# A change to a kernel

A Trainium2 kernel in raw Bass. Each change is traced through the code before it is run; then its result is given, and at the end why.

## The inputs

From the reference program:

~~~python
kernel_name = 'mk_decoder_postln_d1_seqx_r2_c735e5'
~~~

The reference program's inputs, by name, type and shape:

~~~text
x: float32 [16, 224, 512]
ctx_1024: float32 [16, 750, 512]
L0_attn_Wq: float32 [32, 32]
L0_attn_Wk: float32 [32, 32]
L0_attn_Wv: float32 [32, 32]
L0_attn_Wu: float32 [512, 512]
L0_attn_bu: float32 [512]
L0_xattn_Wq: float32 [512, 512]
L0_xattn_bq: float32 [512]
L0_xattn_Wk: float32 [512, 512]
L0_xattn_bk: float32 [512]
L0_xattn_Wv: float32 [512, 512]
L0_xattn_bv: float32 [512]
L0_ffn_wf: float32 [512, 512]
L0_ffn_uf: float32 [512, 512]
L0_ffn_bf: float32 [512]
L0_ffn_wi: float32 [512, 512]
L0_ffn_ui: float32 [512, 512]
L0_ffn_bi: float32 [512]
L0_ffn_wc: float32 [512, 512]
L0_ffn_uc: float32 [512, 512]
L0_ffn_bc: float32 [512]
L0_ffn_wo: float32 [512, 512]
L0_ffn_uo: float32 [512, 512]
L0_ffn_bo: float32 [512]
L0_ffn_in_c: float32 [512]
~~~

## The kernel

This version passes the check below. Parts that the changes do not touch are left out, as marked.

~~~python
from contextlib import ExitStack
import numpy as np
import concourse.bass as bass
from concourse import mybir
F32 = mybir.dt.float32
F32R = mybir.dt.float32r
BF16 = mybir.dt.bfloat16
ALU = mybir.AluOpType
ACT = mybir.ActivationFunctionType
AX = mybir.AxisListType
B, T, D = 16, 224, 512
H, C = 16, 32
TC = 2
R = T // TC
KC = D // 128
TX = 750
XC, XR = 6, 125
XH = TX // 2
G = 4
NG = H // G
NEG = -1.0e30
EPS = 1e-5
def wait(eng, sem, value):
    if not (isinstance(value, int) and value <= 0):
        eng.wait_ge(sem, value)
def within(n, end):
    return not isinstance(n, int) or 0 <= n < end
def self_attention(nc, io, x1):
    with ExitStack() as ctx:
        def sb(name, shape, dt=F32):
            return ctx.enter_context(nc.sbuf_tensor("a_" + name, shape, dt))
        def sem(name):
            return ctx.enter_context(nc.semaphore("a_" + name))
        identity = sb("identity", [128, 128])
        identity_b = sb("identity_b", [R, R], BF16)
        mask = sb("mask", [R, G, R], BF16)
        wq3 = sb("wq3", [C, 3, C])
        wk3 = sb("wk3", [C, 3, C])
        a_f = sb("a_f", [3 * C, 3 * C])
        a_stack = sb("a_stack", [3 * C, 3 * C], F32R)
        wv_diag = sb("wv_diag", [128, 128])
# ... lines 42 to 48 stand in the diff
        v_hi = sb("v_hi", [R, 2, TC, 128], F32R)
        v_lo = sb("v_lo", [R, 2, TC, 128], F32R)
        zs = sb("zs", [3 * C, 2, G, T], F32R)
        nmax = sb("nmax", [R, 2, TC, G])
        rsum = sb("rsum", [R, 2, TC, G])
        rinv = sb("rinv", [R, 2, TC, G])
        p0 = sb("p0", [R, 2, G, R])
        p1 = sb("p1", [R, 2, G, T])
        pt0_hi = sb("pt0_hi", [R, 2, G, T], F32R)
# ... lines 58 to 67 stand in the diff
        veps = sb("veps", [R, TC, 1])
        mhalf = sb("mhalf", [R, TC, 1])
        rstd = sb("rstd", [R, TC, 1])
        xn = sb("xn", [R, TC, D])
        ps_s = ctx.enter_context(nc.psum_tensor("a_ps_s", [128, 3, 512], F32))
        ps_t = ctx.enter_context(nc.psum_tensor("a_ps_t", [128, 3, 512], F32))
        ps_y = ctx.enter_context(nc.psum_tensor("a_ps_y", [128, 2, 512], F32))
        const_ready = sem("const_ready")
        w_in = sem("w_in")
        diag_in = sem("diag_in")
        bu_in = sem("bu_in")
        prep_id = sem("prep_id")
        prep_mm = sem("prep_mm")
        prep_act = sem("prep_act")
        prep_dve = sem("prep_dve")
        xs_in = [sem(f"xs_in{i}") for i in range(NG)]
        v_in = [sem(f"v_in{i}") for i in range(NG)]
        res_in = sem("res_in")
# ... lines 86 to 91 left out
        zl_done = sem("zl_done")
# ... lines 93 to 97 left out
        t_done = sem("t_done")
        pth_done = sem("pth_done")
        ptl_done = sem("ptl_done")
        pv_done = sem("pv_done")
# ... lines 102 to 108 stand in the diff
        veps_done = sem("veps_done")
        rstd_done = sem("rstd_done")
        xn_done = sem("xn_done")
        stored = sem("stored")
        STEPS = B * NG
        block = ctx.enter_context(nc.Block())
        @block.sync
        def _(sp):
# ... lines 117 to 120 left out
            sp.wait_ge(const_ready, 1)
            for g in range(G):
                sp.dma_start(wv_diag[C * g:C * g + C, C * g:C * g + C], io["wv"]).then_inc(diag_in, 16)
            sp.dma_start(bu_all[:], io["bu"].rearrange("(a d) -> a d", a=1).to_broadcast((R, D))).then_inc(bu_in, 16)
            def loads(b, g):
                n = NG * b + g
                wait(sp, xl_done, n - 3)
                for j in range(3):
                    sp.dma_start(xs_raw[C * j:C * j + C, g, :, :],
                                 io["xt"][b, :, G * g:G * g + G, :]).then_inc(xs_in[g], 16)
                if g >= 2:
# ... lines 132 to 147 stand in the diff
                sp.dma_start(x1[b].rearrange("(c p) d -> p c d", p=R), xn[:]).then_inc(stored, 16)
            for b in range(3):
                for g in range(NG):
                    loads(b, g)
            with sp.Fori(3, B) as b:
                for g in range(NG):
# ... lines 154 to 159 stand in the diff
            sp.wait_ge(stored, 16 * B)
        @block.tensor
        def _(pe):
            pe.wait_ge(const_ready, 5)
            pe.wait_ge(w_in, 7 * 16)
            pe.wait_ge(diag_in, 4 * 16)
            pe.matmul(ps_y[0:3 * C, 0, 0:3 * C], wq3[:, :, :], wk3[:, :, :], start=True, stop=True).then_inc(prep_mm, 1)
            for k in range(KC):
                if k >= 2:
                    pe.wait_ge(prep_dve, k)
                pe.matmul(ps_s[:, k % 2, :], wv_diag[:], wu_raw[:, k, :], start=True, stop=True).then_inc(prep_mm, 1)
            def z(n, g):
                if not within(n, STEPS):
                    return
                wait(pe, xl_done, n + 1)
                for half in range(2):
                    wait(pe, zl_done, 2 * (n - 1) + half + 1)
                    wait(pe, yl_done, 2 * (n - 5) + half + 1)
                    pe.matmul(ps_y[0:3 * C, half, 0:2 * T], a_stack[:], xs[:, g, 2 * half:2 * half + 2, :],
                              start=True, stop=True).then_inc(z_done, 1)
            def s(n, g):
                if not within(n, STEPS):
                    return
                wait(pe, zl_done, 2 * (n + 1))
# ... lines 184 to 197 left out
            def t(n, g):
                if not within(n, STEPS):
                    return
                wait(pe, norm_done, 2 * (n + 1))
                for half in range(2):
                    wait(pe, ptl_done, 3 * (n - 1) + half + 1)
                    for h in (2 * half, 2 * half + 1):
                        at = (h % 2) * T
                        pe.transpose(ps_t[0:R, half, at:at + R], p0[:, g % 2, h, :], identity[0:R, 0:R])
                        mm = pe.transpose(ps_t[0:R, half, at + R:at + T], p1[:, g % 2, h, 0:R], identity[0:R, 0:R])
                    mm.then_inc(t_done, 1)
                wait(pe, ptl_done, 3 * n)
                for h in range(G):
                    mm = pe.transpose(ps_t[0:R, 2, h * R:h * R + R], p1[:, g % 2, h, R:T], identity[0:R, 0:R])
                mm.then_inc(t_done, 1)
            def pv(n, g, b):
                if not within(n, STEPS):
                    return
                wait(pe, ptl_done, 3 * (n + 1))
                wait(pe, vl_done, n + 1)
                last_z = min(n + 4, STEPS - 1) if isinstance(n, int) else n + 4
# ... lines 219 to 226 stand in the diff
                                  start=(i == 0), stop=False, skip_group_check=True)
                        later = ps_y[:, half, 0:2 * T].rearrange("p (h t) -> p h t", h=2)[:, :, R:T]
# ... lines 229 to 266 stand in the diff
            act.activation(a_f[:], ps_y[0:3 * C, 0, 0:3 * C], ACT.Copy, scale=float(D) ** -0.5).then_inc(prep_act, 1)
            act.wait_ge(prep_act, 1)
            act.activation(a_stack[:], a_f[:], ACT.Copy).then_inc(prep_act, 1)
# ... lines 270 to 275 stand in the diff
                wait(act, t_done, 3 * (n - 1))
                for bank in banks:
                    wait(act, max_done, 3 * n + bank + 1)
                    c = 0 if bank == 0 else 1
                    for h in range(G) if bank == 0 else (2 * bank - 2, 2 * bank - 1):
                        src = ps_s[0:R, 0, h * R:h * R + R] if c == 0 else ps_s[0:R, bank, (h % 2) * T:(h % 2) * T + T]
                        e = act.activation((p1 if c else p0)[:, g % 2, h, :], src, ACT.Exp, bias=nmax[:, g % 2, c, h:h + 1],
                                           accum_out=rsum[:, g % 2, c, h:h + 1])
                    e.then_inc(exp_done, 1)
            def pth(n, g):
                if not within(n, STEPS):
                    return
                wait(act, pv_done, 2 * (n - 1))
                for half in range(2):
                    wait(act, t_done, 3 * n + half + 1)
# ... lines 291 to 305 stand in the diff
                    return
                wait(act, s_done, 3 * (n - 1))
                for half in range(2):
                    wait(act, z_done, 2 * n + half + 1)
# ... lines 310 to 332 stand in the diff
            dve.tensor_tensor(a_stack[2 * C:3 * C, :], a_f[2 * C:3 * C, :], a_stack[2 * C:3 * C, :], ALU.subtract).then_inc(prep_dve, 1)
# ... lines 334 to 339 stand in the diff
                wait(dve, xs_in[g], 48 * (b + 1))
                wait(dve, s_done, 3 * (n - 3))
                dve.tensor_copy(xs[:, g, :, :], xs_raw[:, g, :, :]).then_inc(xh_done, 1)
            def vh(n, g, b):
                if not within(n, STEPS):
# ... lines 345 to 348 left out
            def smax(n, g, banks):
                if not within(n, STEPS):
# ... lines 351 to 359 left out
            def inverse(n, g):
                if not within(n, STEPS):
# ... lines 362 to 365 left out
            def ptl(n, g, banks):
                if not within(n, STEPS):
                    return
                for bank in banks:
                    wait(dve, pth_done, 3 * n + bank + 1)
                    if bank < 2:
                        hi, lo = (pt[:, g % 2, 2 * bank:2 * bank + 2, :] for pt in (pt0_hi, pt0_lo))
                        src = ps_t[0:R, bank, 0:2 * T]
                    else:
# ... lines 375 to 387 stand in the diff
                    return
                for half in range(2):
# ... lines 390 to 402 stand in the diff
                for c in range(TC):
                    wait(dve, r_done, TC * b + c + 1)
                    dve.bn_stats(stats[:, c, :], r[:, c, :]).then_inc(stats_done, 1)
                for c in range(TC):
                    dve.wait_ge(prep_act, 1)
                    wait(dve, stats_done, TC * b + c + 1)
                    dve.bn_aggr(mv[:, c, :], stats[:, c, :]).then_inc(mv_done, 1)
                wait(dve, mv_done, TC * (b + 1))
                dve.tensor_scalar(veps[:, :, 0], mv[:, :, 1], EPS, None, ALU.add).then_inc(veps_done, 1)
            def norm(b):
# ... lines 413 to 416 left out
                for c in range(TC):
                    dve.tensor_scalar(xn[:, c, :], r[:, c, :], mv[:, c, 0:1], rstd[:, c, :], ALU.subtract, ALU.mult)\
                       .then_inc(xn_done, 1)
            xh(0, 0, 0)
            xh(1, 1, 0)
# ... lines 422 to 428 stand in the diff
                    smax(n, g, (0,))
                    ptl(n - 2, (g - 2) % NG, (0,))
                    smax(n, g, (1, 2))
# ... lines 432 to 452 stand in the diff
            pool.memset(wv_diag[:], 0.0).then_inc(const_ready, 1)
            pool.memset(identity[:], 1.0).then_inc(const_ready, 1)
            pool.memset(mask[:], 0.0).then_inc(const_ready, 1)
            pool.memset(mhalf[:], -0.5).then_inc(const_ready, 1)
            pool.wait_ge(const_ready, 4)
            pool.affine_select(out=identity[:], in_=identity[:], compare_op=ALU.is_equal, fill=0.0, base=0,
                               pattern=[[-1, 128]], channel_multiplier=1).then_inc(prep_id, 1)
            pool.affine_select(out=mask[:], in_=mask[:], compare_op=ALU.is_ge, fill=NEG, base=0,
# ... lines 461 to 467 stand in the diff
                wait(pool, xh_done, n + 1)
                wait(pool, norm_done, 2 * (n - 3))
                wait(pool, vl_done, n - 5)
                low = xs[C:2 * C, g, :, :]
                pool.tensor_tensor(low, xs_raw[C:2 * C, g, :, :], low, ALU.subtract).then_inc(xl_done, 1)
            def vl(n, g):
                if not within(n, STEPS):
                    return
                wait(pool, vh_done, n + 1)
                wait(pool, xl_done, min(n + 6, STEPS) if isinstance(n, int) else n + 6)
                wait(pool, pv_done, 2 * (n - 1))
                pool.tensor_tensor(v_lo[:, g % 2, :, :], v_raw[:, g, :, :], v_hi[:, g % 2, :, :], ALU.subtract)\
                    .then_inc(vl_done, 1)
            def normalise(n, g):
                if not within(n, STEPS):
                    return
                wait(pool, rinv_done, n + 1)
                wait(pool, xl_done, min(n + 4, STEPS) if isinstance(n, int) else n + 4)
# ... lines 486 to 499 stand in the diff
                wait(pool, veps_done, b + 1)
                wait(pool, xn_done, TC * b)
                pool.tensor_tensor(rstd[:], veps[:], mhalf[:], ALU.pow).then_inc(rstd_done, 1)
                wait(pool, rstd_done, b + 1)
            xl(0, 0)
            xl(1, 1)
            xl(2, 2)
            def steps(b):
# ... lines 508 to 519 stand in the diff
                steps(b)
            steps(B - 1)
            steps(B)
            power(B - 1)
def split_weights(nc, name, plan):
    with ExitStack() as ctx:
# ... lines 526 to 531 left out
        def _(sp):
            for i, (dram, _, _) in enumerate(plan):
# ... lines 534 to 536 left out
        def _(act):
            for i, (_, hi, _) in enumerate(plan):
                act.wait_ge(landed[i % 2], 16 * (i // 2 + 1))
                act.activation(hi[:], raw[i % 2][:], ACT.Copy).then_inc(rounded, 1)
        @block.vector
        def _(dve):
            for i, (_, hi, lo) in enumerate(plan):
                dve.wait_ge(rounded, i + 1)
                dve.tensor_tensor(lo[:], raw[i % 2][:], hi[:], ALU.subtract).then_inc(split, 1)
def cross_attention(nc, io, x1, x2):
    with ExitStack() as ctx:
        def sb(name, shape, dt=F32):
            return ctx.enter_context(nc.sbuf_tensor("x_" + name, shape, dt))
        def sem(name):
            return ctx.enter_context(nc.semaphore("x_" + name))
        identity = sb("identity", [128, 128])
# ... lines 553 to 562 left out
        weight_products(nc, io, identity, m_hi, m_lo, zbias, kbias, qk_bias, bv_all, mhalf)
# ... lines 564 to 594 left out
        ps_s = ctx.enter_context(nc.psum_tensor("x_ps_s", [128, 4, 512], F32))
        ps_g = ctx.enter_context(nc.psum_tensor("x_ps_g", [128, 2, 512], F32))
        ps_h = ctx.enter_context(nc.psum_tensor("x_ps_h", [128, 2, 512], F32))
# ... lines 598 to 627 left out
        r_done = sem("r_done")
# ... lines 629 to 632 left out
        xn_done = sem("xn_done")
# ... lines 634 to 638 left out
        def _(sp):
# ... lines 640 to 648 left out
            def store(b):
                sp.wait_ge(xn_done, TC * (b + 1))
# ... lines 651 to 653 left out
            with sp.Fori(2, B) as b:
# ... lines 655 to 660 left out
        def _(pe):
            pe.wait_ge(pad_done, 2)
            def x1_turn(b):
                wait(pe, x1_in, 16 * (b + 1))
                wait(pe, otl_done, b - 1)
                for k in range(KC):
                    for c in range(TC):
                        mm = pe.transpose(ps_g[:, k // 2, (k % 2) * T + c * R:(k % 2) * T + c * R + R],
                                          x1_raw[:, c, 128 * k:128 * k + 128], identity[0:R, 0:R])
                mm.then_inc(x1t_done, 1)
            def p_turn(b):
                wait(pe, exp_done, TC * (b + 1))
                for j in range(XC):
                    for c in range(TC):
                        mm = pe.transpose(ps_s[0:XR, j // 2, (j % 2) * T + c * R:(j % 2) * T + c * R + R],
                                          p[:, c, XR * j:XR * j + XR], identity[0:R, 0:R])
                mm.then_inc(pt_done, 1)
            def zt(b):
                wait(pe, x1tl_done, b + 1)
                wait(pe, r_done, TC * (b - 1))
                for ck in range(KC):
                    i = 0
                    for m, x in ((m_hi, x1t_hi), (m_lo, x1t_hi), (m_hi, x1t_lo)):
                        for k in range(KC):
                            mm = pe.matmul(pair(ps_h, ck), m[:, k, 128 * ck:128 * ck + 128], x[:, k, :],
                                           start=(i == 0), stop=(i == 3 * KC - 1))
                            i += 1
                mm.then_inc(zt_done, 1)
            def ot(b):
                wait(pe, ptl_done, b + 1)
                wait(pe, cxl_done, XC * (b + 1))
                wait(pe, x1tl_done, min(b + 2, B) if isinstance(b, int) else b + 2)
                for dk in range(KC):
                    i = 0
                    for v, q in ((cx_hi, pt_hi), (cx_lo, pt_hi), (cx_hi, pt_lo)):
                        for j in range(XC):
                            mm = pe.matmul(pair(ps_g, dk), v[:, j, 128 * dk:128 * dk + 128], q[:, j, :],
                                           start=(i == 0), stop=(i == 3 * XC - 1))
                            i += 1
                mm.then_inc(ot_done, 1)
            def s(b):
# ... lines 702 to 704 left out
                for c in range(TC):
                    i = 0
                    for z, x in ((zt_hi, ct_hi), (zt_hi, ct_lo), (zt_lo, ct_hi)):
                        for k in range(KC):
                            for half in range(2):
                                mm = pe.matmul(ps_s[0:R, 2 * c + half, 0:XH + 1], z[:, k, c * R:c * R + R],
                                               x[:, k, half * XH:half * XH + XH + 1], start=(i == 0), stop=(i == 3 * KC - 1))
                            i += 1
                    mm.then_inc(s_done, 1)
            def out(b):
                wait(pe, otl_done, b + 1)
                wait(pe, ztl_done, min(b + 2, B) if isinstance(b, int) else b + 2)
                for c in range(TC):
                    i = 0
                    for y, w in ((ot_hi, wv_hi), (ot_hi, wv_lo), (ot_lo, wv_hi)):
                        for k in range(KC):
                            mm = pe.matmul(ps_h[0:R, c, :], y[:, k, c * R:c * R + R], w[:, k, :],
                                           start=(i == 0), stop=(i == 3 * KC - 1))
                            i += 1
                mm.then_inc(out_done, 1)
# ... lines 725 to 738 left out
            with pe.Fori(1, B) as b:
# ... lines 740 to 742 left out
        def _(act):
            def x1th(b):
                wait(act, x1t_done, b + 1)
                wait(act, zt_done, b)
                act.activation(x1t_hi[:, 0:2, :], ps_g[:, 0, 0:2 * T], ACT.Copy)
                act.activation(x1t_hi[:, 2:4, :], ps_g[:, 1, 0:2 * T], ACT.Copy).then_inc(x1th_done, 1)
            def cth(b):
                wait(act, ct_in, 16 * (b + 1))
                wait(act, s_done, TC * b)
                for k in range(KC):
                    act.activation(ct_hi[:, k, 0:TX], ct_raw[:, k, :], ACT.Copy).then_inc(cth_done, 1)
            def pth(b):
                wait(act, pt_done, b + 1)
                wait(act, ot_done, b)
                for j in range(XC // 2):
                    a = act.activation(pt_hi[:, 2 * j:2 * j + 2, :], ps_s[0:XR, j, 0:2 * T], ACT.Copy)
# ... lines 759 to 765 left out
            def oth(b):
                wait(act, ot_done, b + 1)
                wait(act, out_done, b)
                act.activation(ot_hi[:, 0:2, :], ps_g[:, 0, 0:2 * T], ACT.Copy)
                act.activation(ot_hi[:, 2:4, :], ps_g[:, 1, 0:2 * T], ACT.Copy).then_inc(oth_done, 1)
            def cxh(b):
                wait(act, cx_in, 16 * (b + 1))
                wait(act, ot_done, b)
                for j in range(XC):
                    act.activation(cx_hi[:, j, :], cx_raw[:, j, :], ACT.Copy).then_inc(cxh_done, 1)
            def exp(b):
                wait(act, pt_done, b)
                wait(act, rinv_done, b)
                for c in range(TC):
                    wait(act, shift_done, TC * b + c + 1)
                    act.activation(p[:, c, :].rearrange("p (a t) -> p a t", a=2), ps_s[0:R, 2 * c:2 * c + 2, 0:XH],
                                   ACT.Exp, bias=shift[:, c:c + 1], accum_out=rsum[:, c:c + 1]).then_inc(exp_done, 1)
            def step(b):
# ... lines 784 to 792 left out
                if within(b, B):
                    cxh(b)
                    exp(b)
            step(0)
            with act.Fori(1, B) as b:
# ... lines 798 to 800 left out
        def _(dve):
            def x1tl(b):
                wait(dve, x1th_done, b + 1)
                dve.tensor_tensor(x1t_lo[:, 0:2, :], ps_g[:, 0, 0:2 * T], x1t_hi[:, 0:2, :], ALU.subtract)
                dve.tensor_tensor(x1t_lo[:, 2:4, :], ps_g[:, 1, 0:2 * T], x1t_hi[:, 2:4, :], ALU.subtract).then_inc(x1tl_done, 1)
            def row_bias(b):
                for c in range(TC):
                    wait(dve, dot_done, TC * b + c)
                    dve.tensor_tensor_reduce(out=dot[:], in0=x1_raw[:, c, :], in1=kbias[:], scale=1.0, scalar=0.0,
                                             op0=ALU.mult, op1=ALU.add, accum_out=rowdot[:, c:c + 1]).then_inc(dot_done, 1)
                wait(dve, dot_done, TC * (b + 1))
                wait(dve, shift_done, TC * b)
                dve.tensor_scalar(rowbias[:], rowdot[:], qk_bias[:, 0:1], None, ALU.add).then_inc(rowbias_done, 1)
            def ptl(b):
                wait(dve, pth_done, b + 1)
                for j in range(XC // 2):
                    q = dve.tensor_tensor(pt_lo[:, 2 * j:2 * j + 2, :], ps_s[0:XR, j, 0:2 * T], pt_hi[:, 2 * j:2 * j + 2, :],
                                          ALU.subtract)
                q.then_inc(ptl_done, 1)
            def ztl(b):
                wait(dve, zth_done, b + 1)
                for k in range(KC):
                    q = dve.scalar_tensor_tensor(out=zt_lo[:, k, :], in0=pair(ps_h, k), scalar=zbias[:, k:k + 1],
                                                 in1=zt_hi[:, k, :], op0=ALU.add, op1=ALU.subtract)
                q.then_inc(ztl_done, 1)
            def otl(b):
                wait(dve, oth_done, b + 1)
                dve.tensor_tensor(ot_lo[:, 0:2, :], ps_g[:, 0, 0:2 * T], ot_hi[:, 0:2, :], ALU.subtract)
                dve.tensor_tensor(ot_lo[:, 2:4, :], ps_g[:, 1, 0:2 * T], ot_hi[:, 2:4, :], ALU.subtract).then_inc(otl_done, 1)
            def row_max(b):
                wait(dve, rowbias_done, b + 1)
                for c in range(TC):
# ... lines 833 to 835 left out
                    dve.tensor_tensor(biased_max[:, c:c + 1], smax[:, c:c + 1], rowbias[:, c:c + 1], ALU.add).then_inc(biased_done, 1)
                    wait(dve, biased_done, TC * b + c + 1)
                    wait(dve, exp_done, TC * (b - 1) + c + 1)
                    dve.tensor_tensor(shift[:, c:c + 1], rowbias[:, c:c + 1], biased_max[:, c:c + 1], ALU.subtract)\
                       .then_inc(shift_done, 1)
            def residual(b):
                wait(dve, out_done, b + 1)
                wait(dve, x1b_done, b + 1)
                for c in range(TC):
                    dve.scalar_tensor_tensor(out=r[:, c, :], in0=ps_h[0:R, c, :], scalar=rinv[:, c:c + 1], in1=x1b[:, c, :],
                                             op0=ALU.mult, op1=ALU.add).then_inc(r_done, 1)
                for c in range(TC):
                    wait(dve, r_done, TC * b + c + 1)
                    dve.bn_stats(stats[:, c, :], r[:, c, :]).then_inc(stats_done, 1)
                for c in range(TC):
                    dve.wait_ge(pad_done, 1)
                    wait(dve, stats_done, TC * b + c + 1)
                    dve.bn_aggr(mv[:, c, :], stats[:, c, :]).then_inc(mv_done, 1)
                wait(dve, mv_done, TC * (b + 1))
                dve.tensor_scalar(veps[:, :, 0], mv[:, :, 1], EPS, None, ALU.add).then_inc(veps_done, 1)
            def inverse(b):
                wait(dve, exp_done, TC * (b + 1))
                wait(dve, r_done, TC * b)
                dve.reciprocal(rinv[:], rsum[:]).then_inc(rinv_done, 1)
            def norm(b):
                wait(dve, rstd_done, b + 1)
                wait(dve, stored, 16 * b)
                for c in range(TC):
                    dve.tensor_scalar(xn[:, c, :], r[:, c, :], mv[:, c, 0:1], rstd[:, c, :], ALU.subtract, ALU.mult)\
                       .then_inc(xn_done, 1)
            def step(b):
# ... lines 867 to 877 left out
                if within(b - 1, B):
                    residual(b - 1)
# ... lines 880 to 883 left out
            with dve.Fori(1, B) as b:
# ... lines 885 to 887 left out
        def _(pool):
            pool.memset(ct_hi[:, :, TX:TX + 2].bitcast(F32), 0.0).then_inc(pad_done, 1)
            pool.memset(ct_lo[:, :, TX:TX + 2].bitcast(F32), 0.0).then_inc(pad_done, 1)
            def step(b):
                if within(b, B):
                    for k in range(KC):
                        wait(pool, cth_done, KC * b + k + 1)
                        pool.tensor_tensor(ct_lo[:, k, 0:TX], ct_raw[:, k, :], ct_hi[:, k, 0:TX], ALU.subtract).then_inc(ctl_done, 1)
                    for j in range(XC):
                        wait(pool, cxh_done, XC * b + j + 1)
                        pool.tensor_tensor(cx_lo[:, j, :], cx_raw[:, j, :], cx_hi[:, j, :], ALU.subtract).then_inc(cxl_done, 1)
                if within(b - 1, B):
                    wait(pool, veps_done, b)
                    wait(pool, xn_done, TC * (b - 1))
                    pool.tensor_tensor(rstd[:], veps[:], mhalf[:], ALU.pow).then_inc(rstd_done, 1)
                if within(b, B):
                    wait(pool, x1_in, 16 * (b + 1))
                    wait(pool, r_done, TC * b)
                    pool.tensor_tensor(x1b[:], x1_raw[:], bv_all[:, :].rearrange("p (a d) -> p a d", a=1).to_broadcast((R, TC, D)),
                                       ALU.add).then_inc(x1b_done, 1)
            step(0)
            with pool.Fori(1, B) as b:
                step(b)
            step(B)
def weight_products(nc, io, identity, m_hi, m_lo, zbias, kbias, qk_bias, bv_all, mhalf):
    with ExitStack() as ctx:
        wq = ctx.enter_context(nc.sbuf_tensor("xp_wq", [128, KC, D], F32))
        wk = ctx.enter_context(nc.sbuf_tensor("xp_wk", [128, KC, D], F32))
        bq = ctx.enter_context(nc.sbuf_tensor("xp_bq", [128, KC, 1], F32))
        bk = ctx.enter_context(nc.sbuf_tensor("xp_bk", [128, KC, 1], F32))
        bk_all = ctx.enter_context(nc.sbuf_tensor("xp_bk_all", [128, KC, R], F32))
        ones = ctx.enter_context(nc.sbuf_tensor("xp_ones", [128, R], F32))
        ps = ctx.enter_context(nc.psum_tensor("xp_ps", [128, 8, 512], F32))
# ... lines 921 to 928 left out
        def _(sp):
            sp.dma_start(wq[:], io["xwq"].rearrange("(k p) e -> p k e", p=128)).then_inc(w_in, 16)
            sp.dma_start(wk[:], io["xwk"].rearrange("(k p) e -> p k e", p=128)).then_inc(w_in, 16)
            sp.dma_start(bv_all[:], io["xbv"].rearrange("(a d) -> a d", a=1).to_broadcast((R, D))).then_inc(w_in, 16)
# ... lines 933 to 937 left out
        def _(pool):
            pool.memset(identity[:], 1.0).then_inc(made, 1)
# ... lines 940 to 942 left out
            pool.affine_select(out=identity[:], in_=identity[:], compare_op=ALU.is_equal, fill=0.0, base=0,
                               pattern=[[-1, 128]], channel_multiplier=1).then_inc(made, 1)
        @block.vector
        def _(dve):
# ... lines 947 to 950 left out
            for dk in range(KC):
                dve.wait_ge(hi_done, dk + 1)
                dve.tensor_tensor(m_lo[:, dk, :], ps[:, dk, :], m_hi[:, dk, :], ALU.subtract).then_inc(lo_done, 1)
# ... lines 954 to 958 left out
        def _(act):
            for dk in range(KC):
                act.wait_ge(mm_done, dk + 1)
                act.activation(m_hi[:, dk, :], ps[:, dk, :], ACT.Copy).then_inc(hi_done, 1)
        @block.tensor
        def _(pe):
            pe.wait_ge(w_in, 80)
            for dk in range(KC):
                for k in range(KC):
                    mm = pe.matmul(ps[:, dk, :], wq[:, k, 128 * dk:128 * dk + 128], wk[:, k, :], start=(k == 0), stop=(k == KC - 1))
                mm.then_inc(mm_done, 1)
# ... lines 970 to 975 left out
            for k in range(KC):
                mm = pe.matmul(ps[0:R, 6, 0:1], bk_all[:, k, :], bq[:, k, :], start=(k == 0), stop=(k == KC - 1))
            mm.then_inc(mm_done, 1)
def feed_forward(nc, io, x2, out):
    with ExitStack() as ctx:
        c_hi = ctx.enter_context(nc.sbuf_tensor("f_c_hi", [128, KC, T], F32R))
        c_lo = ctx.enter_context(nc.sbuf_tensor("f_c_lo", [128, KC, T], F32R))
        identity = ctx.enter_context(nc.sbuf_tensor("f_identity", [128, 128], F32))
        wo, uo = (tuple(ctx.enter_context(nc.sbuf_tensor(f"f_{n}_{part}", [128, KC, D], F32R)) for part in ("hi", "lo"))
                  for n in ("wo", "uo"))
        recurrence(nc, io, x2, identity, c_hi, c_lo, wo, uo)
        output_gate(nc, io, x2, out, identity, c_hi, c_lo, wo, uo)
def recurrence(nc, io, x2, identity, c_hi, c_lo, wo, uo):
    GATES = ("f", "i", "c")
    HC = KC // 2
    with ExitStack() as ctx:
        def sb(name, shape, dt=F32):
            return ctx.enter_context(nc.sbuf_tensor("f_" + name, shape, dt))
        def sem(name):
            return ctx.enter_context(nc.semaphore("f_" + name))
# ... lines 996 to 1010 left out
        ps_x = ctx.enter_context(nc.psum_tensor("f_ps_x", [128, 2, 512], F32))
# ... lines 1012 to 1035 left out
        def _(sp):
# ... lines 1037 to 1042 left out
            with nc.allow_non_contiguous_dma(reason="biases by partition"):
                for j, n in enumerate(GATES):
# ... lines 1045 to 1049 left out
            with sp.Fori(1, B) as b:
                load(b)
        @block.gpsimd
        def _(pool):
            pool.memset(identity[:], 1.0).then_inc(made, 1)
# ... lines 1055 to 1058 left out
            for i in range(6, 8):
# ... lines 1060 to 1064 left out
                pool.tensor_tensor(lo[:], w_raw[i % 3][:], hi[:], ALU.subtract).then_inc(w_split, 1)
        @block.tensor
        def _(pe):
            pe.wait_ge(made, 3)
            def x_turn(b):
                wait(pe, x2_in, 16 * (b + 1))
                wait(pe, xtl_done, b)
                for k in range(KC):
                    for q in range(TC):
                        mm = pe.transpose(ps_x[:, k // 2, (k % 2) * T + q * R:(k % 2) * T + q * R + R],
                                          x2_raw[:, q, 128 * k:128 * k + 128], identity[0:R, 0:R])
                mm.then_inc(xt_done, 1)
            def x_part(b):
                wait(pe, xtl_done, b + 1)
                for half in range(2):
                    for j, n in enumerate(GATES):
# ... lines 1081 to 1084 left out
                        for k2 in range(HC):
                            i = 0
                            for wp, xp in ((0, xt_hi), (1, xt_hi), (0, xt_lo)):
                                for k in range(KC):
                                    m = HC * half + k2
                                    mm = pe.matmul(region(bank, k2), w["w" + n][wp][:, k, 128 * m:128 * m + 128], xp[:, k, :],
                                                   start=(k2 == 0 and i == 0), stop=False, skip_group_check=True)
                                    i += 1
                mm.then_inc(xpart_done, 1)
            def c_part(b):
                wait(pe, cl_done, 2 * (b + 1))
                for half in range(2):
                    for j, n in enumerate(GATES):
# ... lines 1098 to 1100 left out
                        for k2 in range(HC):
                            i = 0
                            for up, cp in ((0, c_hi), (1, c_hi), (0, c_lo)):
                                for k in range(KC):
                                    m = HC * half + k2
                                    mm = pe.matmul(region(bank, k2), w["u" + n][up][:, k, 128 * m:128 * m + 128], cp[:, k, :],
                                                   start=False, stop=(i == 3 * KC - 1), skip_group_check=True)
                                    i += 1
                        mm.then_inc(gate_done, 1)
# ... lines 1110 to 1120 left out
        def _(act):
            act.wait_ge(b_in, 64)
            act.activation(bias[:, 0:2, :], bias_raw[:, 0:2, :], ACT.Copy, scale=0.5).then_inc(bias_done, 1)
            act.activation(bias[:, 2, :], bias_raw[:, 2, :], ACT.Copy).then_inc(bias_done, 1)
            act.wait_ge(bias_done, 2)
            def xth(b):
# ... lines 1127 to 1129 left out
                act.activation(xt_hi[:, 2:4, :], ps_x[:, 1, 0:2 * T], ACT.Copy).then_inc(xth_done, 1)
# ... lines 1131 to 1204 left out
def output_gate(nc, io, x2, out, identity, c_hi, c_lo, wo, uo):
    SLOTS = 4
    with ExitStack() as ctx:
        def sb(name, shape, dt=F32):
            return ctx.enter_context(nc.sbuf_tensor("o_" + name, shape, dt))
        def sem(name):
            return ctx.enter_context(nc.semaphore("o_" + name))
# ... lines 1212 to 1225 left out
        ps_x = ctx.enter_context(nc.psum_tensor("o_ps_x", [128, 2, 2, 512], F32))
        ps_o = ctx.enter_context(nc.psum_tensor("o_ps_o", [128, 2, 2, 512], F32))
# ... lines 1228 to 1238 left out
        r_done = sem("r_done")
# ... lines 1240 to 1266 left out
        def _(pe):
            for q in range(TC):
                i = 0
                for cp, up in ((c_hi, 0), (c_hi, 1), (c_lo, 0)):
                    for k in range(KC):
                        mm = pe.matmul(ps_o[0:R, 0, q, :], cp[:, k, q * R:q * R + R], uo[up][:, k, :],
# ... lines 1273 to 1275 left out
            def turn(i, u):
# ... lines 1277 to 1281 left out
                for k in range(KC):
                    for q in range(TC):
                        mm = pe.transpose(ps_x[:, s, k // 2, (k % 2) * T + q * R:(k % 2) * T + q * R + R],
                                          x2_raw[:, u % SLOTS, q, 128 * k:128 * k + 128], identity[0:R, 0:R])
                mm.then_inc(xt_done, 1)
            def product(i, u):
# ... lines 1288 to 1292 left out
                for q in range(TC):
                    j = 0
                    for xp, wp in ((xt_hi, 0), (xt_hi, 1), (xt_lo, 0)):
                        for k in range(KC):
                            mm = pe.matmul(ps_o[0:R, s, q, :], xp[:, s, k, q * R:q * R + R], wo[wp][:, k, :],
# ... lines 1298 to 1301 left out
            def steps(i):
                for u in range(SLOTS):
                    turn(i, u + 1)
                    product(i, u)
# ... lines 1306 to 1310 left out
        def _(act):
# ... lines 1312 to 1326 left out
            def steps(i):
                for u in range(SLOTS):
                    xth(SLOTS * i + u + 1, u + 1)
                    tanh(SLOTS * i + u, u)
# ... lines 1331 to 1335 left out
        def _(dve):
# ... lines 1337 to 1356 left out
            def statistics(n, u):
                if not within(n, B):
                    return
                s = u % 2
                wait(dve, r_done, n + 1)
                for q in range(TC):
                    v = dve.bn_stats(stats[:, s, q, :], r[:, s, q, :])
                v.then_inc(stats_done, 1)
                dve.wait_ge(base_done, 1)
                wait(dve, stats_done, n + 1)
                for q in range(TC):
                    v = dve.bn_aggr(mv[:, s, q, :], stats[:, s, q, :])
                v.then_inc(mv_done, 1)
                wait(dve, mv_done, n + 1)
                dve.tensor_scalar(veps[:, s, :, 0], mv[:, s, :, 1], EPS, None, ALU.add).then_inc(veps_done, 1)
# ... lines 1372 to 1381 left out
            def steps(i):
                for u in range(SLOTS):
                    n = SLOTS * i + u
                    xtl(n + 1, u + 1)
                    statistics(n - 1, u + 1)
                    with_base(n, u)
                    norm(n - 1, u + 1)
# ... lines 1389 to 1395 left out
        def _(pool):
            pool.memset(mhalf[:], -0.5).then_inc(made, 1)
            pool.wait_ge(made, 1)
            def residual(n, u):
                wait(pool, h_done, n + 1)
                wait(pool, y_done, n - 1)
                pool.tensor_tensor(r[:, u % 2, :, :], h[:, u % 2, :, :], x2_raw[:, u, :, :], ALU.add).then_inc(r_done, 1)
# ... lines 1403 to 1406 left out
            def steps(i):
                for u in range(SLOTS):
                    residual(SLOTS * i + u, u)
                    power(SLOTS * i + u, u)
# ... lines 1411 to 1454 left out
~~~

## The check

Each version is built for the chip and then run in the instruction-level simulator with its race detector on. The run must end, and the outputs must be finite and agree with the reference within bounds. A version can fail by a data race, a semaphore race, a deadlock, NaN or inf, wrong values, a read of memory that it has not written, or a refusal by the build. The simulator fills memory that was never written with NaN and refuses most reads of bytes that still belong to an earlier tile.

## Change 1, to the kernel above

~~~diff
--- before.py
+++ after.py
@@ -42,7 +42,10 @@
         wu_raw = sb("wu_raw", [128, KC, D])
         w_hi = sb("w_hi", [128, KC, D], F32R)
         w_lo = sb("w_lo", [128, KC, D], F32R)
+        identity_r = sb("identity_r", [R, R], F32R)
         bu_all = sb("bu_all", [R, D])
+        bu_hi = sb("bu_hi", [R, D], F32R)
+        bu_lo = sb("bu_lo", [R, D], F32R)
         xs_raw = sb("xs_raw", [3 * C, NG, G, T])
         xs = sb("xs", [3 * C, NG, G, T], F32R)
         v_raw = sb("v_raw", [R, NG, TC, 128])
@@ -58,10 +61,9 @@
         pt0_lo = sb("pt0_lo", [R, 2, G, T], F32R)
         pt1_hi = sb("pt1_hi", [R, 2, G, R], F32R)
         pt1_lo = sb("pt1_lo", [R, 2, G, R], F32R)
-        yt_hi = sb("yt_hi", [128, NG, T], F32R)
-        yt_lo = sb("yt_lo", [128, NG, T], F32R)
+        yt_hi = sb("yt_hi", [128, 2, NG, T], F32R)
+        yt_lo = sb("yt_lo", [128, 2, NG, T], F32R)
         xres = sb("xres", [R, TC, D])
-        xb = sb("xb", [R, TC, D])
         r = sb("r", [R, TC, D])
         stats = sb("stats", [R, TC, 6])
         mv = sb("mv", [R, TC, 2])
@@ -102,7 +104,6 @@
         yh_done = sem("yh_done")
         yl_done = sem("yl_done")
         wu_done = sem("wu_done")
-        xb_done = sem("xb_done")
         r_done = sem("r_done")
         stats_done = sem("stats_done")
         mv_done = sem("mv_done")
@@ -132,16 +133,16 @@
                     values(b, g - 2)
                 elif within(b - 1, B):
                     values(b - 1, g + 2)
-                if g == 2 and within(b - 3, B):
+                if g == 1 and within(b - 2, B):
+                    residual_input(b - 2)
+                if g == 3 and within(b - 3, B):
                     store(b - 3)
-                if g == 3 and within(b - 1, B):
-                    residual_input(b - 1)
             def values(b, g):
                 wait(sp, vl_done, NG * b + g - 3)
                 sp.dma_start(v_raw[:, g, :, :], io["x"][b, :, 128 * g:128 * g + 128]
                              .rearrange("(c p) d -> p c d", p=R)).then_inc(v_in[g], 16)
             def residual_input(b):
-                wait(sp, xb_done, b)
+                wait(sp, r_done, TC * b)
                 sp.dma_start(xres[:], io["x"][b].rearrange("(c p) d -> p c d", p=R)).then_inc(res_in, 16)
             def store(b):
                 sp.wait_ge(xn_done, TC * (b + 1))
@@ -154,6 +155,7 @@
                     loads(b, g)
             values(B - 1, 2)
             values(B - 1, 3)
+            residual_input(B - 2)
             residual_input(B - 1)
             for b in range(B - 3, B):
                 store(b)
@@ -219,8 +221,8 @@
                 for half in range(2):
                     wait(pe, zl_done, 2 * last_z + half + 1)
                     wait(pe, yl_done, 2 * (n - 1) + half + 1)
-                    if g == 0:
-                        wait(pe, r_done, TC * (b - 1) + half + 1)
+                    if g < TC and half == 1:
+                        wait(pe, r_done, TC * (b - 1) + g + 1)
                     terms = ((v_hi, pt0_hi, pt1_hi), (v_hi, pt0_lo, pt1_lo), (v_lo, pt0_hi, pt1_hi))
                     for i, (v, pt0, pt1) in enumerate(terms):
                         pe.matmul(ps_y[:, half, 0:2 * T], v[:, g % 2, 0, :], pt0[:, g % 2, 2 * half:2 * half + 2, :],
@@ -229,38 +231,44 @@
                         mm = pe.matmul(later, v[:, g % 2, 1, :], pt1[:, g % 2, 2 * half:2 * half + 2, :],
                                        start=False, stop=(i == 2), skip_group_check=True)
                     mm.then_inc(pv_done, 1)
-            def wu(b):
+            def wu(b, odd, c):
                 if not within(b, B):
                     return
-                wait(pe, yl_done, 2 * NG * (b + 1))
-                last_z = min(NG * b + 8, STEPS - 1) if isinstance(b, int) else NG * b + 8
-                for c in range(TC):
-                    wait(pe, zl_done, 2 * last_z + c + 1)
-                    i = 0
-                    for y, w in ((yt_hi, w_hi), (yt_hi, w_lo), (yt_lo, w_hi)):
-                        for k in range(KC):
-                            mm = pe.matmul(ps_y[0:R, c, :], y[:, k, c * R:c * R + R], w[:, k, :],
-                                           start=(i == 0), stop=(i == 3 * KC - 1))
-                            i += 1
-                    mm.then_inc(wu_done, 1)
-            pe.wait_ge(prep_dve, 1 + KC)
+                if c == 0:
+                    wait(pe, yl_done, 2 * NG * (b + 1))
+                last_z = NG * b + 8 + c
+                last_z = min(last_z, STEPS - 1) if isinstance(b, int) else last_z
+                wait(pe, zl_done, 2 * (last_z + 1))
+                for bu in (bu_hi, bu_lo):
+                    pe.matmul(ps_y[0:R, 1, :], identity_r[:], bu[:], start=(bu is bu_hi), stop=False)
+                terms = ((yt_hi, w_hi), (yt_hi, w_lo), (yt_lo, w_hi))
+                for i, (y, w) in enumerate(terms):
+                    for k in range(KC):
+                        mm = pe.matmul(ps_y[0:R, 1, :], y[:, odd, k, c * R:c * R + R], w[:, k, :],
+                                       start=False, stop=(i == 2 and k == KC - 1))
+                mm.then_inc(wu_done, 1)
+            pe.wait_ge(prep_dve, 2 + KC)
             z(0, 0)
             z(1, 1)
-            def steps(b):
+            def steps(b, odd):
                 for g in range(NG):
                     n = NG * b + g
                     s(n, g)
                     if g == 3:
-                        wu(b - 1)
+                        wu(b - 1, 1 - odd, 0)
+                    if g == 0:
+                        wu(b - 2, odd, 1)
                     pv(n - 3, (g - 3) % NG, b if g == 3 else b - 1)
                     t(n - 1, (g - 1) % NG)
                     z(n + 2, (g + 2) % NG)
-            steps(0)
-            steps(1)
-            with pe.Fori(2, B - 1) as b:
-                steps(b)
-            steps(B - 1)
-            steps(B)
+            for b in range(4):
+                steps(b, b % 2)
+            with pe.Fori(2, B // 2 - 1) as i:
+                for odd in range(2):
+                    steps(2 * i + odd, odd)
+            for b in range(B - 2, B + 1):
+                steps(b, b % 2)
+            wu(B - 1, (B - 1) % 2, 1)
         @block.scalar
         def _(act):
             act.wait_ge(prep_mm, 1)
@@ -270,6 +278,10 @@
             for k in range(KC):
                 act.wait_ge(prep_mm, 2 + k)
                 act.activation(w_hi[:, k, :], ps_s[:, k % 2, :], ACT.Copy).then_inc(prep_act, 1)
+            act.wait_ge(const_ready, 5)
+            act.activation(identity_r[:], identity[0:R, 0:R], ACT.Copy).then_inc(prep_act, 1)
+            act.wait_ge(bu_in, 16)
+            act.activation(bu_hi[:], bu_all[:], ACT.Copy).then_inc(prep_act, 1)
             def exp(n, g, banks):
                 if not within(n, STEPS):
                     return
@@ -291,15 +303,15 @@
                     act.activation(pt0_hi[:, g % 2, 2 * half:2 * half + 2, :], ps_t[0:R, half, 0:2 * T], ACT.Copy).then_inc(pth_done, 1)
                 wait(act, t_done, 3 * (n + 1))
                 act.activation(pt1_hi[:, g % 2, :, :], ps_t[0:R, 2, 0:G * R], ACT.Copy).then_inc(pth_done, 1)
-            def yh(n, g, b):
+            def yh(n, g, b, odd):
                 if not within(n, STEPS):
                     return
                 if g == 0:
-                    wait(act, wu_done, TC * b)
+                    wait(act, wu_done, TC * (b - 1))
                 for half in range(2):
                     wait(act, pv_done, 2 * n + half + 1)
                     for h in (2 * half, 2 * half + 1):
-                        y = act.activation(yt_hi[C * h:C * h + C, g, :], ps_y[C * h:C * h + C, half, (h % 2) * T:(h % 2) * T + T], ACT.Copy)
+                        y = act.activation(yt_hi[C * h:C * h + C, odd, g, :], ps_y[C * h:C * h + C, half, (h % 2) * T:(h % 2) * T + T], ACT.Copy)
                     y.then_inc(yh_done, 1)
             def zh(n, g):
                 if not within(n, STEPS):
@@ -310,23 +322,23 @@
                     act.activation(zs[:, g % 2, 2 * half:2 * half + 2, :], ps_y[0:3 * C, half, 0:2 * T], ACT.Copy).then_inc(zh_done, 1)
             zh(0, 0)
             zh(1, 1)
-            def steps(b):
+            def steps(b, odd):
                 for g in range(NG):
                     n = NG * b + g
+                    late = g in (0, 3)
                     pth(n - 2, (g - 2) % NG)
-                    exp(n, g, (0, 1))
-                    if g == 3:
-                        exp(n, g, (2,))
-                    yh(n - 3, (g - 3) % NG, b)
-                    if g != 3:
+                    exp(n, g, (0, 1, 2) if late else (0, 1))
+                    yh(n - 3, (g - 3) % NG, b, odd if g == 3 else 1 - odd)
+                    if not late:
                         exp(n, g, (2,))
                     zh(n + 2, (g + 2) % NG)
-            steps(0)
-            steps(1)
-            with act.Fori(2, B - 1) as b:
-                steps(b)
-            steps(B - 1)
-            steps(B)
+            for b in range(4):
+                steps(b, b % 2)
+            with act.Fori(2, B // 2 - 1) as i:
+                for odd in range(2):
+                    steps(2 * i + odd, odd)
+            for b in range(B - 2, B + 1):
+                steps(b, b % 2)
         @block.vector
         def _(dve):
             dve.wait_ge(prep_act, 2)
@@ -334,6 +346,8 @@
             for k in range(KC):
                 dve.wait_ge(prep_act, 3 + k)
                 dve.tensor_tensor(w_lo[:, k, :], ps_s[:, k % 2, :], w_hi[:, k, :], ALU.subtract).then_inc(prep_dve, 1)
+            dve.wait_ge(prep_act, 4 + KC)
+            dve.tensor_tensor(bu_lo[:], bu_all[:], bu_hi[:], ALU.subtract).then_inc(prep_dve, 1)
             def xh(n, g, b):
                 if not within(n, STEPS):
                     return
@@ -375,13 +389,13 @@
                         hi, lo = (pt[:, g % 2, :, :] for pt in (pt1_hi, pt1_lo))
                         src = ps_t[0:R, 2, 0:G * R]
                     dve.tensor_tensor(lo, src, hi, ALU.subtract).then_inc(ptl_done, 1)
-            def yl(n, g, half):
+            def yl(n, g, odd, half):
                 if not within(n, STEPS):
                     return
                 wait(dve, yh_done, 2 * n + half + 1)
                 for h in (2 * half, 2 * half + 1):
-                    y = dve.tensor_tensor(yt_lo[C * h:C * h + C, g, :], ps_y[C * h:C * h + C, half, (h % 2) * T:(h % 2) * T + T],
-                                          yt_hi[C * h:C * h + C, g, :], ALU.subtract)
+                    y = dve.tensor_tensor(yt_lo[C * h:C * h + C, odd, g, :], ps_y[C * h:C * h + C, half, (h % 2) * T:(h % 2) * T + T],
+                                          yt_hi[C * h:C * h + C, odd, g, :], ALU.subtract)
                 y.then_inc(yl_done, 1)
             def zl(n, g):
                 if not within(n, STEPS):
@@ -390,13 +404,13 @@
                     wait(dve, zh_done, 2 * n + half + 1)
                     low = zs[2 * C:3 * C, g % 2, 2 * half:2 * half + 2, :]
                     dve.tensor_tensor(low, ps_y[2 * C:3 * C, half, 0:2 * T], low, ALU.subtract).then_inc(zl_done, 1)
-            def residual(b):
+            def residual(b, c):
                 if not within(b, B):
                     return
-                wait(dve, xb_done, b + 1)
-                for c in range(TC):
-                    wait(dve, wu_done, TC * b + c + 1)
-                    dve.tensor_tensor(r[:, c, :], ps_y[0:R, c, :], xb[:, c, :], ALU.add).then_inc(r_done, 1)
+                wait(dve, res_in, 16 * (b + 1))
+                wait(dve, wu_done, TC * b + c + 1)
+                wait(dve, xn_done, TC * b)
+                dve.tensor_tensor(r[:, c, :], ps_y[0:R, 1, :], xres[:, c, :], ALU.add).then_inc(r_done, 1)
             def statistics(b):
                 if not within(b, B):
                     return
@@ -422,7 +436,7 @@
             xh(2, 2, 0)
             zl(0, 0)
             zl(1, 1)
-            def steps(b):
+            def steps(b, odd):
                 for g in range(NG):
                     n = NG * b + g
                     inverse(n - 1, (g - 1) % NG)
@@ -432,21 +446,26 @@
                     ptl(n - 2, (g - 2) % NG, (1, 2))
                     xh(n + 3, (g + 3) % NG, b + (g + 3) // NG)
                     if g == 3:
-                        residual(b - 1)
-                    yl(n - 3, (g - 3) % NG, 0)
-                    yl(n - 3, (g - 3) % NG, 1)
+                        residual(b - 1, 0)
+                    if g == 0:
+                        residual(b - 2, 1)
+                    for half in range(2):
+                        yl(n - 3, (g - 3) % NG, odd if g == 3 else 1 - odd, half)
                     vh(n - 1, (g - 1) % NG, b if g else b - 1)
                     zl(n + 2, (g + 2) % NG)
-                    if g == 3:
-                        statistics(b - 1)
                     if g == 0:
+                        statistics(b - 2)
+                    if g == 1:
                         norm(b - 2)
-            for b in range(3):
-                steps(b)
-            with dve.Fori(3, B - 1) as b:
-                steps(b)
-            steps(B - 1)
-            steps(B)
+            for b in range(4):
+                steps(b, b % 2)
+            with dve.Fori(2, B // 2 - 1) as i:
+                for odd in range(2):
+                    steps(2 * i + odd, odd)
+            for b in range(B - 2, B + 1):
+                steps(b, b % 2)
+            residual(B - 1, 1)
+            statistics(B - 1)
             norm(B - 1)
         @block.gpsimd
         def _(pool):
@@ -461,7 +480,6 @@
                                pattern=[[0, G], [-1, R]], channel_multiplier=1).then_inc(prep_id, 1)
             pool.wait_ge(prep_id, 2)
             pool.tensor_copy(identity_b[:], identity[0:R, 0:R]).then_inc(const_ready, 1)
-            pool.wait_ge(bu_in, 16)
             def xl(n, g):
                 if not within(n, STEPS):
                     return
@@ -486,14 +504,6 @@
                 for c, p, w in ((0, p0, R), (1, p1, T)):
                     inv = rinv[:, g % 2, c, :].rearrange("p (h a) -> p h a", a=1).to_broadcast((R, G, w))
                     pool.tensor_tensor(p[:, g % 2, :, :], p[:, g % 2, :, :], inv, ALU.mult).then_inc(norm_done, 1)
-            def residual_bias(b):
-                if not within(b, B):
-                    return
-                wait(pool, res_in, 16 * (b + 1))
-                wait(pool, r_done, TC * b)
-                pool.tensor_tensor(xb[:], xres[:], bu_all[:, :].rearrange("p (a d) -> p a d", a=1).to_broadcast((R, TC, D)), ALU.add)\
-                    .then_inc(xb_done, 1)
-                wait(pool, xb_done, b + 1)
             def power(b):
                 if not within(b, B):
                     return
@@ -508,12 +518,10 @@
                 for g in range(NG):
                     n = NG * b + g
                     normalise(n - 1, (g - 1) % NG)
-                    if g == 0:
+                    if g == 1:
                         power(b - 2)
                     xl(n + 3, (g + 3) % NG)
                     vl(n - 2, (g - 2) % NG)
-                    if g == 1:
-                        residual_bias(b - 1)
             for b in range(3):
                 steps(b)
             with pool.Fori(3, B - 1) as b:
~~~

### Trace

1. The diff, hunk by hunk.
 - SBUF: adds identity_r, bu_hi and bu_lo, gives yt_hi/yt_lo a parity dimension, and drops xb and xb_done.
 - SP: residual_input(b-2) at g 1, store at g 3, and a tail residual_input(B-2). residual_input now waits on r_done.
 - PE pv: the r_done wait moves to half 1 for g 0 and 1.
 - PE wu: one c per call, always ps_y bank 1, with the bias as two identity matmuls. c=0 runs at step g 3, c=1 at the next g 0, plus a tail call. Loops are by parity.
 - ACT: makes identity_r and bu_hi; yh takes odd; exp order changes at g 0.
 - DVE: makes bu_lo, splits residual by c, moves statistics and norm, adds a tail.
 - Pool: residual_bias and its bu_in wait go; power moves to g 1.

2. Space and operands. Main buffers in bytes per partition: xs_raw 14336, xs 14336, wu_raw and w_hi/w_lo 24576, pt0 pair 14336, the new yt pair 14336, and the rest; the total is near 155 KiB, well under 208 KiB. The bias matmul has K=112, M=112, N=512 with F32R operands on both sides, one full bank. That is legal.

3. Who fills the new names? prep_act counts a_f 1, a_stack 2, w_hi 3 to 6, identity_r 7, bu_hi 8. DVE waits `4 + KC` = 8, then bu_lo makes prep_dve 1+4+1 = 6. PE waits `2 + KC` = 6. identity_r is made on ACT after `const_ready, 5`, and the fifth increment follows `prep_id, 2`. bu_all is covered by `bu_in, 16` on ACT, and DVE inherits it through prep_act. Closed.

4. yt parity. yh(4b, 0, b) sits at ACT step b, g 3, slot odd; g 0..2 of step b+1 use `1 - odd`, the same slot. wu(b-1, 1-odd, 0) and wu(b-2, odd, 1) read b's parity. Reuse: yh for b waits `TC * (b - 1)`, so both halves of wu(b-2) are complete. Closed.

5. Does wu overwrite a live z or pv in bank 1? For c=0, n=4b+7, and the last z issued is 4b+8: last_z = 4b+8, wait 2(4b+9). The last pv is 4b+3, and yl_done 8(b+1) covers it. For c=1, n=4b+8, and the last z is 4b+9: matched by `+ c`. The last pv is 4b+4, and wu(c=1) has no yl wait. PE earlier issued z(4b+9), whose half 1 waited yl_done 2(4b+4)+2, exactly that pv. Closed by z's own wait.

6. Does the next writer of bank 1 respect residual's read? After wu(b,0) comes pv(4b+4), g=0, argument b+1: half 1 waits r_done 2b+1. After wu(b,1) comes pv(4b+5), g=1, argument b+1: half 1 waits 2b+2. A middle trip, b=5: after wu(5,0) at n=27, pv(24) waits 11; after wu(5,1) at n=28, pv(25) waits 12. Both match. Half 0 has no wait but wu no longer touches bank 0. Note that wu(b,1) itself holds no r_done wait: its safety against residual(b,0) rests on the intervening pv.

7. xres and r. residual_input(b) waits r_done 2b, so xres has been read before its reload. The tail issues b=14, then 15 after r_done 30. residual(b,c) waits xn_done 2b, so norm(b-1) has read r. statistics(b) follows residual(b,1) on DVE.

8. Could the moved pieces deadlock? At g 0, DVE's residual(b-2,1) needs PE's wu, which follows s(n) and needs zl and yl results from earlier DVE steps. ACT's exp bank 2 needs smax(n), which precedes residual on DVE, and exp now precedes yh. norm(b) at step 4b+9 needs Pool's power at its g 1, behind normalise(n-1), whose rinv is issued earlier, and store(b-1), which SP issues in loads(b+2,3) behind xl_done 4b+8, long met. For the tail, norm(14) at step 65 needs store(13), behind residual_input(15), which waits r_done 30, reached at step 64. No cycle appears.

9. Last trips on PE. `for b in range(B - 2, B + 1)` ends with steps(16, 0). At g 0, n=64: wu(14, 0, 1), then pv(61) waits r_done 30. At g 3, n=67: s(67) returns since STEPS is 64; wu(15, 1, 0) writes ps_y[0:R, 1, :] and raises wu_done to 31. Then pv(64), t(66) and z(69) all return at `if not within(n, STEPS)`. No instruction, hence no r_done wait, is issued.

10. The next PE instruction is the tail `wu(B - 1, (B - 1) % 2, 1)`. c is 1, so the yl wait is skipped. last_z = min(69, 63) = 63, and the wait is zl_done 128, already met by the time of c=0, which asked for the same 128. Its first matmul has `start=(bu is bu_hi)` true and writes ps_y[0:R, 1, :], the bank holding wu(15,0)'s result.

11. Is that result consumed by then? DVE's residual(15, 0) at step 16, g 3 waits res_in 256, wu_done 31 and xn_done 30, then reads `ps_y[0:R, 1, :]`. It cannot start before wu_done 31, and PE continues to wu(15,1) immediately after that increment. The only signal after the read is r_done 31, and PE does not wait on it between the two. The write and the read are on two engines, the same bank and quadrants, unordered. The PSUM page of the Trainium skill says that TensorE write against VectorE read on one bank × quadrant raises a collision and that nothing arbitrates.

12. Could an indirect order exist? wu(15,1) waits only on zl_done, whose 128th increment belongs to zl(63), at DVE step 61, before residual(15,0) in DVE order. All of wu's body is printed, as are the PE steps and tail. Nothing orders the pair on any schedule.

13. Weighing. Steady-state trips are closed by pv's r_done waits, and build, space and deadlock checks close. The final batch loses the pv that carried r_done 31, so the tail wu overwrites bank 1 against residual(15,0). Wrong values for batch 15 would also follow, but the race detector should meet the unordered access first. The forecast is a data race on ps_y bank 1 at the end of self-attention.

Verdict before the run: it fails with a data race (chance of passing: 4 in 100).

### Result

The version failed with a data race.

~~~text
PsumBankConflict: PSUM bank conflict (core 0): Activation READ(a_ps_y) and the earlier PE WRITE(a_ps_y) both use PSUM bank 7, partitions 64-95, and nothing orders them: the earlier instruction is PE instruction #2739 and engine Activation is only synchronized with PE instructions through #2719.
Prior Instruction I-2453 :  PE Matmult out=[dt.float32@a_ps_y_set+512:[[1024, 112], [1, 512]]] in=[dt.float32r@a_w_lo_set+512:[[2048, 128], [1, 512]], dt.float32r@a_yt_hi_set+336:[[1792, 128], [1, 112]]] start_tensor_calc=False stop_tensor_calc=False tile_size=(128, 128) tile_position=(0, 0) 
Current Instruction I-3762 : ACT Activation wait:S[a_pv_done]>=122 out=[dt.float32r@a_yt_hi_set+115584:[[1792, 32], [1, 224]]] in=[dt.float32@a_ps_y_set+66048:[[1024, 32], [1, 224]], 0, 1, 0] func=ActivationFunctionType.Copy 
~~~

## Trying a fix

The Activation instruction waits `a_pv_done` >= 122 and reads bank 1 from partition 64, so it is half 1 of yh(60, 0, 15, 1). The PE write reads `yt_hi` at 336, which is parity 0, k 1, c 1: wu(14, 0, 1). At step 63 PE issues pv(60), but z(65) returns; step 64 then starts that wu. Its new `if c == 0:` skips the only `yl_done` wait. Step 5 relied on z(4b+9), which does not exist for b=14, so pv(60)'s result is overwritten before yh and yl read it. A repair must wait for yl_done 122 there. Placing it in `wu` covers every batch, capped at STEPS. Steps 10 to 12 found the same slip at wu(15, 1, 1): it must also wait for r_done 31, because pv(64) returns.

~~~diff
--- before.py
+++ after.py
@@ -235,6 +235,9 @@
                 if not within(b, B):
                     return
-                if c == 0:
-                    wait(pe, yl_done, 2 * NG * (b + 1))
+                last_y = NG * b + 3 + c
+                last_y = min(last_y, STEPS - 1) if isinstance(b, int) else last_y
+                wait(pe, yl_done, 2 * (last_y + 1))
+                if c == 1:
+                    wait(pe, r_done, TC * b + 1)
                 last_z = NG * b + 8 + c
                 last_z = min(last_z, STEPS - 1) if isinstance(b, int) else last_z
~~~

wu(14, 0, 1) now waits yl_done 122, and yl follows yh's read. wu(15, 1, 1) waits yl_done 128 and r_done 31. In middle trips z and pv already imply both counts. At the end, residual(14, 0) and yl(60) run at DVE step 63, and residual(15, 0) needs only wu(15, 1, 0), so no cycle appears. SBUF is unchanged. The remaining risk is a later fault in left-out lines or in the later phases. Chance of passing: 90 in 100.

The patched version passed the check.

The run confirms that the two added waits clear the reported conflict and that the check finds nothing behind it; the patched version was not run on a chip. This is a cure, and the waits repeat known counts in middle trips. It removes only the unsafe overlap of the second `wu` with yh(60) and yl(60), and with residual(15, 0) in the tail. The sentence above that residual(15, 0) needs only wu(15, 1, 0) is too short: it also waits for `res_in` 256 and `xn_done` 30, but neither needs the tail `wu`, so there is still no cycle. No run tested the `r_done` lines alone; that wait could also stand just before the tail `wu`.

## Why change 1 failed

The deciding rule is that two engines may not use one bank × quadrant unordered. It is in the message and on the Trainium skill's PSUM page; by that page a chip raises an error, and can give wrong data, when the two accesses meet in time. Here yh and yl could also read overwritten values.

Before the change, one wait for `2 * NG * (b + 1)` of `yl_done` stood ahead of both halves of `wu`, with no pv between them. Each half also had its own bank, so the second could not touch what residual read of the first.

The trace in hindsight. The outcome was right, but the run reported another pair than the forecast one. Steps 9 to 12 decided it with wu(15,1) against residual(15,0). That pair is unordered in the printed code and the patched version guards it, but the failing run stopped earlier, so the pair was never reported.

Step 5 is false at the end: "z(4b+9), whose half 1 waited yl_done 2(4b+4)+2, exactly that pv". For b=14 that z is never issued; the last z half, in z(63), asked for 118. Step 13's "The final batch loses the pv that carried r_done 31" is true, but protection fails first at batch 14, through the missing z. Step 2's "near 155 KiB" is about 135 KiB from the printed declarations.

The failing run left the deadlock and value checks unsettled. The patched version passed both, with the rest of the change in place.

To carry over. When a write relies on a wait held by a neighbouring pipeline stage, retrace it for each of the last batches with the `within` returns applied to every neighbour, since z and pv vanish at different steps.
